# A change to a kernel

A Trainium2 kernel in raw Bass. Each change is traced through the code before it is run; then its result is given, and at the end why.

## The inputs

From the reference program:

~~~python
kernel_name = 'mk_seq_preln_d1_jaxref_r8_549cf1'
_drawn_inputs = setup_inputs
def setup_inputs(seed: int=0):
    np.random.seed(seed)
    _w = jnp.asarray
    def _L0_attn_setup():
        import jax, jax.numpy as jnp
        import numpy as np
        EPS = 1e-05
        HEADS = 16
        DIM_HEAD = 64
        SCALE = DIM_HEAD ** (-0.5)
        def _layernorm(x, g, b):
            mu = jnp.mean(x, axis=-1, keepdims=True)
            var = jnp.var(x, axis=-1, keepdims=True)
            return (x - mu) * jax.lax.rsqrt(var + EPS) * g + b
        key = jax.random.key(seed)
        ks = jax.random.split(key, 4)
        b, n, dim = (2, 256, 128)
        inner = HEADS * DIM_HEAD
        x = jax.random.normal(ks[0], (b, n, dim), dtype=jnp.float32)
        Wq = jax.random.normal(ks[1], (dim, inner), dtype=jnp.float32) * dim ** (-0.5)
        Wkv = jax.random.normal(ks[2], (dim, 2 * DIM_HEAD), dtype=jnp.float32) * dim ** (-0.5)
        Wo = jax.random.normal(ks[3], (inner, dim), dtype=jnp.float32) * inner ** (-0.5)
        return {'x': x, 'ln1_g': jnp.ones((dim,), jnp.float32), 'ln1_b': jnp.zeros((dim,), jnp.float32), 'Wq': Wq, 'Wkv': Wkv, 'Wo': Wo, 'ln2_g': jnp.ones((dim,), jnp.float32), 'ln2_b': jnp.zeros((dim,), jnp.float32)}
    _L0_attn_in = _L0_attn_setup()
    def _L0_ffn_setup():
        import jax, jax.numpy as jnp
        import numpy as np
        H = 128
        F = 512
        E = 8
        TOP_K = 2
        B, S = (1, 256)
        key = jax.random.key(seed)
        k0, k1, k2, k3 = jax.random.split(key, 4)
        hidden_states = jax.random.normal(k0, (B, S, H), dtype=jnp.float32)
        gate_w = jax.random.normal(k1, (E, H), dtype=jnp.float32) * 0.02
        gate_up_w = jax.random.normal(k2, (E, 2 * F, H), dtype=jnp.float32) * 0.02
        down_w = jax.random.normal(k3, (E, H, F), dtype=jnp.float32) * 0.02
        return {'hidden_states': hidden_states, 'gate_w': gate_w, 'gate_up_w': gate_up_w, 'down_w': down_w}
    _L0_ffn_in = _L0_ffn_setup()
    _d = {'L0_attn_x': _L0_attn_in['x'], 'L0_attn_ln1_g': _L0_attn_in['ln1_g'], 'L0_attn_ln1_b': _L0_attn_in['ln1_b'], 'L0_attn_Wq': _L0_attn_in['Wq'], 'L0_attn_Wkv': _L0_attn_in['Wkv'], 'L0_attn_Wo': _L0_attn_in['Wo'], 'L0_attn_ln2_g': _L0_attn_in['ln2_g'], 'L0_attn_ln2_b': _L0_attn_in['ln2_b'], 'L0_ffn_gate_w': _L0_ffn_in['gate_w'], 'L0_ffn_gate_up_w': _L0_ffn_in['gate_up_w'], 'L0_ffn_down_w': _L0_ffn_in['down_w']}
    _x0 = _d['L0_attn_x']
    _d['L0_attn_x'] = jax.random.normal(jax.random.fold_in(jax.random.key(seed), 1), (4, 512, 128), dtype=_x0.dtype)
    del _x0
    return _d
def setup_inputs(seed=0):
    import zlib
    import numpy as np
    out = dict(_drawn_inputs(seed))
    spreads = {'L0_attn_ln1_g': (1.0, 0.2),
     'L0_attn_ln1_b': (0.0, 0.1),
     'L0_attn_ln2_g': (1.0, 0.2),
     'L0_attn_ln2_b': (0.0, 0.1)}
    factors = {'L0_ffn_gate_w': 8.0, 'L0_ffn_gate_up_w': 8.0, 'L0_ffn_down_w': 8.0}
    for name, (base, spread) in spreads.items():
        noise = np.random.default_rng([zlib.crc32(name.encode()), seed]).standard_normal(out[name].shape)
        drawn = base * np.exp(spread * noise) if base else spread * noise
        out[name] = jnp.asarray(drawn.astype(out[name].dtype))
    for name, factor in factors.items():
        out[name] = (out[name] * factor).astype(out[name].dtype)
    return out
~~~

## The kernel

This version passes the check below. Parts that the changes do not touch are left out, as marked.

~~~python
from contextlib import ExitStack
import concourse.bass as bass
from concourse import mybir
F32 = mybir.dt.float32
F32R = mybir.dt.float32r
U32 = mybir.dt.uint32
ALU = mybir.AluOpType
ACT = mybir.ActivationFunctionType
AX_X = mybir.AxisListType.X
P = 128
HEADS = 16
DH = 64
EPS = 1e-5
UH = 8
UP = UH // 2
JT = 4
TOP_K = 2
Q_SLOTS = 10
# ... lines 19 to 22 left out
def attention_schedule(units):
    slots, lead = UH * JT, MAX_LEAD
    placed = []
    def place(slot, order, kind, u, a):
        placed.append((slot, order, (kind, u, a)))
    for n, kind in enumerate(IN_STEPS):
        place(FIRST_V_AT if kind in ("V", "VC") else -1000 + n, 4, kind, 0, 0)
        for b in range(1, units // 2):
            place(2 * slots * (b - 1) + IN_AT[n] + (LATER if b == 1 else 0), 4, kind, b, 0)
    for b in range(units // 2 - 1):
        at, lag = (AFTER_AT, 2) if b < units // 2 - 2 else (LATE_AFTER_AT, 0.25)
        for n, kind in enumerate(AFTER_STEPS):
            place(2 * slots * (b + 1) + at[n], 4, kind, b, 0)
        for n in range(TOP_K * JT if b < units // 2 - 2 else EARLY_SENDS):
            place(2 * slots * (b + 1) + at[AFTER_STEPS.index("PLACE")] + lag * n, 4.5, "SEND", b, n)
    for pair in range(units * UP):
        u, p = divmod(pair, UP)
        at = (-30, -11, *FIRST_Q_AT)[pair] if pair < 4 else 8 * pair - 19 - lead
        place(at, 3, "Q", u, p)
        place(at + 1, 3, "QHI", u, p)
        place(-8 if pair == 1 else at + 1, 4, "QLO", u, p)
        for jt in range(JT):
            place(8 * pair + PV_AT[jt], 2, "PV", u, p * JT + jt)
        place(8 * pair + PV_AT[-1] + 1, 1, "RAW", u, p)
    for n in range(units * slots):
        u, a = divmod(n, slots)
        place(n, 0, "EXP", u, a)
        place(n - 15 if n < 12 else (n - 12) // 2 if n < 32 else n - 16 - lead, 1, "MAX", u, a)
    for n, (head, _) in enumerate(shifts(units)):
        place(FIRST_SHIFT_AT[n] if n < 2 else JT * head - lead + 1, 3, "SHIFT", n, 0)
    for u in range(units):
        after = slots * (u + 1)
        if u < units - 1:
            place(after + SUM_AT[0], 5, "SUM", u, 0)
            place(after + SUM_AT[1], 5, "SUM", u, 1)
            for n, kind in enumerate(RECIP_STEPS):
# ... lines 59 to 65 stand in the diff
            for n, (kind, a) in enumerate(LAST_STEPS):
                place(after + LAST_SUM_AT[1] + 1, 9 + n, kind, u, a)
    return [step for _, _, step in sorted(placed, key=lambda entry: entry[:2])]
MAX_LEAD = 6
IN_STEPS = ("STAT0", "APPLY0", "XT", "XL", "K", "KL", "V", "VC")
IN_AT = (5, 13, 17, 17, 21, 22, 25, 26)
# ... lines 72 to 79 stand in the diff
LAST_SUM_AT = (-7, 4)
LAST_STEPS = (("SUMS", 0), ("SPREAD", 0), ("RECIP", 0), ("GATHER", 0), ("NORM", 0), ("NORM", 1), ("OUT", 0),
              ("NORM", 2), ("OUT", 1), ("NORM", 3), ("OUT", 2), ("OUT", 3))
FIRST_Q_AT = (-3, 3)
# ... lines 84 to 93 left out
ROW = P + 2
# ... lines 95 to 103 left out
def kernel_body(nc, x, ln1_g, ln1_b, wq, wkv, wo, ln2_g, ln2_b, gate_wT, gate_upT, downT,
                              eye, head_rows, sum_rows, low_parts, lower, out):
    NB, S, D = x.shape
    T = NB * S
    TPB = S // P
    E = gate_wT.shape[1]
    F = gate_upT.shape[2] // 2
    FC = F // P
    UNITS = NB * HEADS // UH
    PAIRS = HEADS // 2
    SCALE = float(DH) ** -0.5
    assert D == P and S == 4 * P and JT == TPB and UNITS == 2 * NB
# ... lines 116 to 127 left out
    steps = attention_schedule(UNITS)
# ... lines 129 to 131 left out
    with ExitStack() as whole:
        def sb(stack, name, shape, dt=F32):
            return stack.enter_context(nc.sbuf_tensor(name, shape, dt))
        def ps(stack, name, shape):
            return stack.enter_context(nc.psum_tensor(name, shape, F32))
        def sem(name):
            return whole.enter_context(nc.semaphore(name))
# ... lines 139 to 153 left out
        before = sb(whole, "before", [P, P])
# ... lines 155 to 185 left out
        steps_more = sb(whole, "steps_more", [P, E, JS])
        steps_old = sb(whole, "steps_old", [P, E, JS])
        lengths = sb(whole, "lengths", [P, 2 * E])
        ends = sb(whole, "ends", [P, 2 * E])
# ... lines 190 to 196 stand in the diff
        headsel = sb(whole, "headsel", [P, UP, P], F32R)
        sums = sb(whole, "sums", [P, S])
        spread = sb(whole, "spread", [P, SPREAD])
        rinv = sb(whole, "rinv", [P, SPREAD])
        halves = sb(whole, "halves", [P, 2, SPREAD], F32R)
        rhl = sb(whole, "rhl", [P, S], F32R)
        raw = sb(whole, "raw", [P, RAW_SLOTS, S])
        ao = sb(whole, "ao", [P, 2, S])
        wof = sb(whole, "wof", [P, PAIRS, P])
        q_ps = ps(whole, "q_ps", [P, S])
        pv_ps = ps(whole, "pv_ps", [P, S])
        sum_ps = ps(whole, "sum_ps", [P, S])
        y_ps = ps(whole, "y_ps", [P, S])
        assert (NB - 1) % 2 == 1 and E == EXPERTS and S % SLOT == 0
# ... lines 211 to 241 left out
        w_in = [sem(f"w_in{e}") for e in range(E)]
# ... lines 243 to 253 left out
        def link_pool(pool, ins):
            ins.then_inc(pool_own, 1)
            count["pool"] += 1
            pool.wait_ge(pool_own, count["pool"])
# ... lines 258 to 270 left out
        def ln_rsqrt(pool, twice=False):
# ... lines 272 to 279 left out
            nc.gpsimd.tensor_tensor(offset[:, :], neg_mean[:, :], rstd[:, :], ALU.mult).then_inc(ln_rstd, 1)
        def ln_apply(act, dst, src, tiles=range(TPB)):
# ... lines 282 to 321 left out
        def after_scalar(act, kind, b, bank):
            if b == LB and kind in ("YT", "YADD", "XNORM"):
                return
            if kind == "YT":
                act.wait_ge(y_turned, b + 1)
                nc.scalar.activation(z[:, :, :], bank[:, :].rearrange("p (t d) -> p t d", d=P),
                                     ACT.Copy).then_inc(z_ready, 1)
# ... lines 329 to 336 left out
            if kind == "X3T":
                act.wait_ge(x3_turned, b + 1)
                nc.scalar.activation(x3T[:, :], bank[:, :], ACT.Copy).then_inc(x3T_ready, 1)
                act.wait_ge(x3_ready, b + 1)
                nc.scalar.activation(xr[:, 1, :, 0:P], xr[:, 0, :, 0:P], ACT.Copy).then_inc(x3_copied, 1)
# ... lines 342 to 419 left out
        def after_vector(dve, kind, b, bank):
# ... lines 421 to 429 left out
            if kind == "CHOOSE0":
# ... lines 431 to 433 left out
                nc.vector.tensor_tensor(pr[:, :, :], logits, most[:, :].unsqueeze(2).broadcast_to([P, TPB, E]),
                                        ALU.subtract).then_inc(logit_less, 1)
# ... lines 436 to 548 left out
        def part_ends(dve, n):
            part = slice(n * E, (n + 1) * E)
            other = lengths[:, part].unsqueeze(1).broadcast_to([P, E, E])
            link(dve, nc.vector.tensor_tensor(cmp[:, n, :, :], other, tri[:, :, :], ALU.mult))
            link(dve, nc.vector.tensor_reduce(ends[:, part], cmp[:, n, :, :], AX_X, ALU.add))
            link(dve, nc.vector.tensor_tensor(ends[:, part], ends[:, part], lengths[:, part], ALU.add))
        def set_list(dve, first, count):
            link(dve, nc.vector.tensor_scalar(tile_j[:, 0:count], tile_j[:, 0:count], float(JS - 1), float(SLOT), ALU.min,
                                              ALU.mult))
            link(dve, nc.vector.scalar_tensor_tensor(out=tile_j[:, 0:count], in0=tile_e[:, 0:count], scalar=float(T),
                                                     in1=tile_j[:, 0:count], op0=ALU.mult, op1=ALU.add))
# ... lines 560 to 563 left out
        def list_rest(dve, kind):
            links = [P, REST, 2 * E]
            if kind == "LIST0":
                link(dve, nc.vector.tensor_reduce(more[:, :], steps_more[:, :, :], AX_X, ALU.add))
                link(dve, nc.vector.tensor_tensor(lengths[:, E:2 * E], more[:, :], starts[:, E:2 * E], ALU.subtract))
# ... lines 569 to 571 left out
            if kind == "LIST1":
# ... lines 573 to 575 left out
                link(dve, nc.vector.tensor_tensor(jumps[:, :], lengths[:, :], jumps[:, :], ALU.subtract))
                link(dve, nc.vector.tensor_scalar(second[:, :], tile_e[:, :], float(E) - 0.5, float(-E), ALU.is_gt, ALU.mult))
                link(dve, nc.vector.tensor_tensor(tile_e[:, :], tile_e[:, :], second[:, :], ALU.add))
            if kind == "LIST2":
                link(dve, nc.vector.tensor_tensor(passed[:, :, :], passed[:, :, :],
                                                  jumps[:, :].unsqueeze(1).broadcast_to(links), ALU.mult))
                link(dve, nc.vector.tensor_reduce(tile_j[:, :], passed[:, :, :], AX_X, ALU.add))
                link(dve, nc.vector.tensor_tensor(tile_j[:, :], places[:, :], tile_j[:, :], ALU.subtract))
                link(dve, nc.vector.tensor_tensor(tile_j[:, :], tile_j[:, :], starts[:, 0:1].broadcast_to([P, REST]),
                                                  ALU.add))
            if kind == "LIST3":
                set_list(dve, FIRST_TILES, REST)
        tile_expert = []
        def load_expert(pe, k):
            tile_expert.append(pe.value_load(tile_at[0:1, 0, k:k + 1], min_val=0, max_val=E - 1))
        def load_gate_up(sp, e):
            sp.dma_start(raw_w[:, e * 2 * F:(e + 1) * 2 * F], gate_upT[e]).then_inc(w_in[e], 16)
        def load_rows(sp, k, dst):
            at = sp.value_load(tile_at[0:1, 1, k:k + 1], min_val=0, max_val=(E + 1) * T - SLOT)
            sp.dma_start(dst, sorted_rows[bass.ds(at, SLOT), :]).then_inc(xs_in[tile_in(k)], 16)
        names = """wkv_in wq_in wo_in ones_set wkv_split wq_split headsel_set
# ... lines 597 to 608 stand in the diff
        vector_heads = [h for h in range(UNITS * UH) if vector_sums(h)]
        vec_sum = sem("vec_sum")
        def sums_done(eng, heads):
            eng.wait_ge(head_sum, sum(h < heads for h in gpsimd_heads))
            if any(h < heads for h in vector_heads):
                eng.wait_ge(vec_sum, sum(h < heads for h in vector_heads))
        def tail_vector(dve, kind, u, a):
            if kind == "RECIP":
                dve.wait_ge(spread_in, 32 * (u + 1))
                link(dve, nc.vector.reciprocal(rinv[:, :], spread[:, :]))
                if u >= 1:
                    dve.wait_ge(rhl_in, 32 * u)
                link(dve, nc.vector.tensor_copy(halves[:, 0, :], rinv[:, :]))
                nc.vector.tensor_tensor(halves[:, 1, :], rinv[:, :], halves[:, 0, :].bitcast(F32),
                                        ALU.subtract).then_inc(recip_done, 1)
            if kind == "NORM":
                k = u * UP + a
# ... lines 626 to 632 stand in the diff
            if kind == "SPREAD":
                sp.wait_ge(sums_copied, u + 1)
                if u >= 1:
                    sp.wait_ge(recip_done, u)
                for half in range(2):
                    sp.dma_start(spread[half * P // 2:(half + 1) * P // 2, :],
                                 sums[half:P:32, :]).then_inc(spread_in, 16)
            if kind == "GATHER":
                sp.wait_ge(recip_done, u + 1)
                if u >= 1:
                    sp.wait_ge(norm_mm, u * UP)
                else:
                    sp.wait_ge(consts_set, 1)
                for part in range(2):
                    sp.dma_start(rhl[part * LOW_ROW:part * LOW_ROW + UH, :].bitcast(F32),
                                 halves[:, part, :].bitcast(F32)).then_inc(rhl_in, 16)
        def tail_scalar(act, kind, u, a):
            if kind == "SUMS":
                act.wait_ge(sum_mm, 2 * (u + 1))
                if u >= 1:
                    act.wait_ge(spread_in, 32 * u)
                nc.scalar.activation(sums[:, :], sum_ps[:, :], ACT.Copy).then_inc(sums_copied, 1)
            if kind == "RAW":
                k = u * UP + a
                act.wait_ge(pv_mm, k + 1)
# ... lines 658 to 663 stand in the diff
                if b >= 1:
                    act.wait_ge(y_turned, b)
# ... lines 666 to 672 stand in the diff
                sums_done(pe, 4 * (k + 1))
                if a == 0 and u >= 1:
                    pe.wait_ge(ao_ready, u * UP)
                for i in range(4):
                    last = nc.tensor.matmul(sum_ps[32 * i:32 * i + 32, :],
                                            sumsel[:, a, :],
                                            psums[:, (4 * k + i) % SUM_SLOTS, :],
                                            start=(a == 0), stop=(a == 1), skip_group_check=True)
                last.then_inc(sum_mm, 1)
            if kind == "NORM":
                k = u * UP + a
                pe.wait_ge(rhl_in, 32 * (u + 1))
                if k >= 1:
                    pe.wait_ge(ao_ready, k)
                nc.tensor.matmul(sum_ps[:, :], headsel[:, a, :], rhl[:, :], start=True,
                                 stop=True).then_inc(norm_mm, 1)
# ... lines 689 to 706 stand in the diff
            xl = sb(att, "xl", [P, 2, S], F32R)
            wqh = sb(att, "wqh", [P, HEADS * DH], F32R)
            wql = sb(att, "wql", [P, HEADS * DH], F32R)
            gcol = sb(att, "gcol", [P, 1])
            bcol = sb(att, "bcol", [P, 1])
            xn = x3
            xnT = z[:, :, :].rearrange("p t d -> p (t d)")
            khh = sb(att, "khh", [P, 2, S], F32R)
            kly = sb(att, "kly", [P, 2, S], F32R)
            v = sb(att, "v", [P, 2, TPB, DH])
            wkh = sb(att, "wkh", [P, P], F32R)
            wkl = sb(att, "wkl", [P, P], F32R)
            wvh = sb(att, "wvh", [P, DH], F32R)
            wvl = sb(att, "wvl", [P, DH], F32R)
            less_max = sb(att, "less_max", [P, 2, 32], F32R)
            mrow = sb(att, "mrow", [32, 2, P], F32R)
            prob = sb(att, "prob", [P, 4, JT, S])
            fold = sb(att, "fold", [P, 2, S])
            blank = raw_w[:, 0:TPB * ROW].rearrange("p (t c) -> p t c", c=ROW)
            idle_rows = q_hm[:, Q_SLOTS - 1, :]
            wq_raw = prob[:, 0, 0:2, :].rearrange("p a s -> p (a s)")
            wk_raw = prob[:, 1, 0, 0:P]
            wv_raw = prob[:, 1, 0, P:P + DH]
            hs_raw = raw[:, RAW_SLOTS - 1, :].rearrange("p (u n) -> p u n", n=P)
            max_ps = ps(att, "max_ps", [P, 2, S])
            s_ps = ps(att, "s_ps", [P, 2, S])
# ... lines 733 to 738 left out
            block = att.enter_context(nc.Block())
            @block.sync
            def _(sp):
                sp.dma_start(x1[:, 0:TPB, :], x_t[0]).then_inc(x1_in[0], 16)
                for dst, src in ((ident[:, :], eye), (gcol[:, :], ln1_g.rearrange("(p o) -> p o", o=1)),
                                 (bcol[:, :], ln1_b.rearrange("(p o) -> p o", o=1)),
                                 (sumsel[:, :, :], sum_rows)):
                    sp.dma_start(dst, src).then_inc(consts_in, 16)
# ... lines 747 to 750 left out
                sp.dma_start(wof[:, :, :], wo.rearrange("(c p) n -> p c n", p=P)).then_inc(wo_in, 16)
                for half in range(2):
                    for part in range(2):
                        row = part * LOW_ROW + half * UH // 2
                        sp.dma_start(hs_raw[row:row + UH // 2, :, :],
                                     head_rows[half + 2 * part:P:32, :, :]).then_inc(hs_in, 16)
                for b in range(1, NB):
                    sp.dma_start(x1[:, b * TPB:(b + 1) * TPB, :], x_t[b]).then_inc(x1_in[b], 16)
                for dst, src in ((g2[:, :], ln2_g.partition_broadcast(P)), (b2[:, :], ln2_b.partition_broadcast(P)),
                                 (gw[:, :], gate_wT), (tri[:, :, :], lower)):
                    sp.dma_start(dst, src).then_inc(consts2_in, 16)
                for kind, u, a in steps:
                    tail_sync(sp, kind, u)
                    if kind == "SHIFT":
# ... lines 765 to 768 left out
                        for h in range(0, heads, 2):
                            slot = (head + h) % Q_SLOTS
                            first = (head % 4 + h) * JT
                            sp.dma_start(q_hm[DH:DH + 1, slot:slot + 2, :].bitcast(F32),
                                         mrow[first:first + 2 * JT, u % 2, :].bitcast(F32)).then_inc(mrow_in[u % 2], 16)
                        if u == 0:
                            sp.wait_ge(blank_set, 1)
                        for n in range(4 * u, min(4 * u + 4, FILLS)):
                            sp.dma_start(sorted_rows[n * S:(n + 1) * S, :].rearrange("(p r) c -> p r c", r=TPB),
# ... lines 778 to 784 stand in the diff
                for k in range(EARLY_ROWS):
                    load_rows(sp, k, xs_early[:, k, :])
            @block.gpsimd
            def _(pool):
                nc.gpsimd.memset(idle_rows.bitcast(F32), 0.0).then_inc(idle_set, 1)
                nc.gpsimd.memset(minus_half[:, :], -0.5).then_inc(half_set, 1)
                pool.wait_ge(half_set, 1)
                def split(raw_ap, high, low, done):
                    link_pool(pool, nc.gpsimd.tensor_scalar(high, raw_ap, 1.0, 1.0, ALU.mult, ALU.mult))
                    nc.gpsimd.tensor_tensor(low, raw_ap, high.bitcast(F32), ALU.subtract).then_inc(done, 1)
                def set_constants(pool):
                    link_pool(pool, nc.gpsimd.memset(blank[:, :, :], 0.0))
                    nc.gpsimd.memset(blank[:, :, P + 1].bitcast(U32), NOWHERE).then_inc(blank_set, 1)
                    link_pool(pool, nc.gpsimd.memset(ones[:, :], 1.0))
                    nc.gpsimd.affine_select(out=before[:, :], in_=ones[:, :], pattern=[[1, P]],
                                            compare_op=ALU.is_gt, fill=0.0, base=0, channel_multiplier=-1)
                    nc.gpsimd.iota(ids[:, :, :, :], pattern=[[S, NB], [T, TOP_K], [1, TPB]], base=0,
# ... lines 802 to 809 left out
                for kind, u, a in steps:
                    if kind == "STAT0":
                        ln_rsqrt(pool, twice=True)
                    if kind == "STAT0" and u == 0:
                        pool.wait_ge(wkv_in, 48)
                        split(wk_raw, wkh[:, :], wkl[:, :], wkv_split)
                        split(wv_raw, wvh[:, :], wvl[:, :], wkv_split)
                        pool.wait_ge(wq_in, 16)
                        for first, end in zip(WQ_PAIRS, WQ_PAIRS[1:]):
                            part = slice(first * P, end * P)
                            split(wq_raw[:, part], wqh[:, part], wql[:, part], wq_split)
                    if kind == "Q":
                        k = u * UP + a
                        pool.wait_ge(q_hi, 2 * (k + 1))
                        slots = slice(2 * k % Q_SLOTS, 2 * k % Q_SLOTS + 2)
                        nc.gpsimd.tensor_scalar(q_hm[0:DH, slots, :], q_hl[0:DH, slots, :].bitcast(F32),
                                                1.0, 1.0, ALU.mult, ALU.mult).then_inc(q_top, 1)
                        if k == 0:
                            link_pool(pool, nc.gpsimd.memset(headsel[:, :, :].bitcast(F32), 0.0))
                            link_pool(pool, nc.gpsimd.memset(rhl[:, :].bitcast(F32), 0.0))
                            pool.wait_ge(hs_in, 64)
                            for part in range(2):
                                held = slice(part * LOW_ROW, part * LOW_ROW + UH)
                                nc.gpsimd.tensor_scalar(headsel[held, :, :], hs_raw[held, :, :], 1.0, 1.0, ALU.mult,
                                                        ALU.mult).then_inc(headsel_set, 1)
                                pool.wait_ge(headsel_set, part + 1)
                            set_constants(pool)
                    if kind == "EXP" and a % JT == JT - 1:
                        head = u * UH + a // JT
                        if not vector_sums(head):
# ... lines 840 to 843 left out
                            nc.gpsimd.tensor_tensor(fold[:, :, :], prob[:, head % 4, 0:2, :],
                                                    prob[:, head % 4, 2:4, :], ALU.add).then_inc(prob_folded, 1)
                            pool.wait_ge(prob_folded, done + 1)
                            if head >= SUM_SLOTS:
# ... lines 848 to 853 stand in the diff
                                                ALU.subtract).then_inc(xl_ready, 1)
                    if (kind, u) == ("YT", 0) or (kind == "VC" and u >= 1):
                        add_offset(pool, u)
                    if kind in AFTER_STEPS:
# ... lines 858 to 861 left out
            def _(dve):
                nc.vector.memset(kly[DH:DH + 1, :, :].bitcast(F32), 1.0).then_inc(ones_set, 1)
                link(dve, nc.vector.memset(less_max[:, :, :].bitcast(F32), 0.0))
                for kind, u, a in steps:
# ... lines 866 to 869 left out
                    if (kind, u) == ("APPLY0", 0):
                        dve.wait_ge(ln_rstd, 1)
                        for t in range(TPB // 2, TPB):
                            last = nc.vector.tensor_scalar(xn[:, t, :], x1[:, t, :], neg_mean[:, t:t + 1],
                                                           rstd[:, t:t + 1], ALU.add, ALU.mult)
                        last.then_inc(xn_ready, 1)
                    if kind == "XT":
# ... lines 877 to 882 left out
                        nc.vector.tensor_scalar(xnT[:, :], q_ps[:, :], gcol[:, :], bcol[:, :], ALU.mult,
                                                ALU.add).then_inc(xnT_sb, 1)
                    if kind == "XL" and b == 0:
                        dve.wait_ge(xh_ready, 1)
                        nc.vector.tensor_tensor(xl[:, 0, :], xnT[:, :], xh[:, 0, :].bitcast(F32),
                                                ALU.subtract).then_inc(xl_ready, 1)
                    if kind == "KL":
                        dve.wait_ge(kh_ready, b + 1)
                        nc.vector.tensor_tensor(kly[0:DH, b % 2, :], k_bank(b)[0:DH, :],
                                                khh[0:DH, b % 2, :].bitcast(F32),
                                                ALU.subtract).then_inc(kl_ready, 1)
                    if kind == "QLO":
                        for hd in range(2):
                            h = 2 * (u * UP + a) + hd
                            dve.wait_ge(q_hi, h + 1)
                            nc.vector.tensor_tensor(q_hl[DH:P, h % Q_SLOTS, :], q_ps[DH * hd:DH * hd + DH, :],
                                                    q_hl[0:DH, h % Q_SLOTS, :].bitcast(F32),
                                                    ALU.subtract).then_inc(q_lo, 1)
# ... lines 901 to 912 left out
                    if kind == "SHIFT":
# ... lines 914 to 918 left out
                        for n in range(P // 32):
                            part = slice(32 * n, 32 * n + 32)
# ... lines 921 to 939 left out
            def _(act):
                for kind, u, a in steps:
# ... lines 942 to 947 left out
                    if kind == "XT":
                        act.wait_ge(xnT_sb, b + 1)
                        if b >= 2:
                            act.wait_ge(q_mm, (b - 1) * PAIRS)
                        nc.scalar.activation(xh[:, b % 2, :], xnT[:, :], ACT.Copy).then_inc(xh_ready, 1)
                    if kind == "K":
                        act.wait_ge(k_mm, b + 1)
                        nc.scalar.activation(khh[:, b % 2, :], k_bank(b)[:, :], ACT.Copy).then_inc(kh_ready, 1)
                    if kind == "VC":
                        act.wait_ge(v_mm, b + 1)
                        nc.scalar.activation(v[:, b % 2, :, :], q_ps[:, 0:TPB * DH].rearrange("p (t d) -> p t d", d=DH),
                                             ACT.Copy).then_inc(v_ready, 1)
                    if kind == "QHI":
# ... lines 961 to 964 left out
                        for hd in range(2):
                            nc.scalar.activation(q_hl[0:DH, (2 * k + hd) % Q_SLOTS, :], q_ps[DH * hd:DH * hd + DH, :],
                                                 ACT.Copy).then_inc(q_hi, 1)
# ... lines 968 to 987 left out
            def _(pe):
# ... lines 989 to 1004 left out
                for kind, u, a in steps:
# ... lines 1006 to 1049 left out
                    if kind == "EXP":
# ... lines 1051 to 1059 left out
                        if a % (2 * JT) == 0:
                            pe.wait_ge(q_top, u * UP + i // 2 + 1)
# ... lines 1062 to 1064 left out
                        slot = k // JT % Q_SLOTS
                        nc.tensor.matmul(s_ps[:, k % 2, :], khh[:, b % 2, keys], q_hl[:, slot, :],
                                         start=True, stop=False)
                        nc.tensor.matmul(s_ps[:, k % 2, :], kly[0:DH + 1, b % 2, keys],
                                         q_hm[0:DH + 1, slot, :],
                                         start=False, stop=True).then_inc(score_mm, 1)
                    if kind == "PV":
                        pair, jt = divmod(a, JT)
                        k = u * UP + pair
# ... lines 1074 to 1082 left out
                                                    stop=(jt == JT - 1))
                        if jt == JT - 1:
                            last.then_inc(pv_mm, 1)
                    if (kind, u, a) == ("SUM", last_unit, 1):
# ... lines 1087 to 1097 stand in the diff
            EOW = 16
            xs_first = sb(moe, "xs_first", [P, FIRST_TILES - EARLY_ROWS, ROW])
            xeh = sb(moe, "xeh", [P, 2, P], F32R)
            xel = sb(moe, "xel", [P, 2, P], F32R)
            xe = sb(moe, "xe", [P, 2, P])
            gl = sb(moe, "gl", [P, 2, F])
            ha = sb(moe, "ha", [P, 2, F])
            ht = sb(moe, "ht", [P, 2, F])
            spare = sb(moe, "spare", [P, 1])
            xs_rest = psums[:, :, :].rearrange("p k c -> p (k c)")[:, 0:REST * ROW].rearrange("p (k c) -> p k c", c=ROW)
            eow = raw[:, :, :].rearrange("p k c -> p (k c)")[:, 0:EOW * P].rearrange("p (k c) -> p k c", c=P)
            part_in = raw_w[:, 0:NB * TOP_K * S].rearrange("p (b n t d) -> p b n t d", b=NB, n=TOP_K, t=TPB)
            gate_ps = ps(moe, "gate_ps", [P, 2, F])
            up_ps = ps(moe, "up_ps", [P, 2, F])
# ... lines 1112 to 1114 left out
            def down_ps(k):
                return (y_ps if k >= TWO_BANKS and k % 2 else sum_ps)[:, 0:P]
            bank = y_ps
# ... lines 1118 to 1121 left out
            names = """wh_ready wd_in xt_mm xeh_ready xel_ready gate_mm up_mm gelu_done ha_ready ht_mm ht_ready
                eow_ready out_ready out_sent wl_ready wl_pool""".split()
# ... lines 1124 to 1132 left out
            ROW_SENDS = range(SEND_AT, SEND_AT + TOP_K * TPB * 2 // 3 + 1)
# ... lines 1134 to 1137 left out
            def results_due(k):
                due = 0
                for turn in range(3, k + 1):
                    step = 1
                    if turn in ROW_SENDS:
                        step = 0
                    elif turn >= ROW_SENDS.stop:
                        step = 1 + (turn - ROW_SENDS.stop) % 2
# ... lines 1146 to 1148 left out
            def low_gate_up(eng, e, done):
                eng.wait_ge(wh_ready, e + 1)
                cols = slice(e * GU, (e + 1) * GU)
                eng.tensor_tensor(wl[:, cols], raw_w[:, cols], wh[:, cols].bitcast(F32), ALU.subtract).then_inc(done, 1)
            def low_gate_up_pieces(pool, e):
                pool.wait_ge(wh_ready, e + 1)
                for n in range(2):
                    cols = slice(e * GU + n * F, e * GU + (n + 1) * F)
                    nc.gpsimd.tensor_tensor(wl[:, cols], raw_w[:, cols], wh[:, cols].bitcast(F32),
                                            ALU.subtract).then_inc(wl_pool, 1)
# ... lines 1159 to 1230 left out
            def _(dve):
                def x_low(k):
# ... lines 1233 to 1235 left out
                    nc.vector.tensor_tensor(xel[:, k % 2, :], xt_ps[:, :], xeh[:, k % 2, :].bitcast(F32),
                                            ALU.subtract).then_inc(xel_ready, 1)
                def hidden(k):
# ... lines 1239 to 1242 left out
                    nc.vector.tensor_tensor(ha[:, k % 2, :], up_ps[:, k % 2, :], gl[:, k % 2, :],
                                            ALU.mult).then_inc(ha_ready, 1)
                def weigh(k):
# ... lines 1246 to 1248 left out
                    nc.vector.tensor_scalar(eow[:, k % EOW, :], down_ps(k), rows(k)[:, P:P + 1], None,
                                            ALU.mult).then_inc(eow_ready, 1)
# ... lines 1251 to 1279 left out
            def _(act):
                def high_weights(e):
                    gate_up = slice(e * GU, (e + 1) * GU)
                    act.wait_ge(w_in[e], 16)
                    nc.scalar.activation(wh[:, gate_up], raw_w[:, gate_up], ACT.Copy).then_inc(wh_ready, 1)
                def x_high(k):
# ... lines 1286 to 1288 left out
                    nc.scalar.activation((xe if k < RAW_TILES else xeh)[:, k % 2, :], xt_ps[:, :],
                                         ACT.Copy).then_inc(xeh_ready, 1)
# ... lines 1291 to 1295 left out
                def take_turned(k):
# ... lines 1297 to 1299 left out
                    nc.scalar.activation(ht[:, k % 2, :], ht_ps[:, :], ACT.Copy).then_inc(ht_ready, 1)
# ... lines 1301 to 1334 left out
            def _(pe):
                def turn_in(k):
                    if k == 0:
                        pe.wait_ge(raw_ready, UNITS * UP)
# ... lines 1339 to 1353 left out
                def turn_hidden(k):
# ... lines 1355 to 1357 left out
                    for c in range(FC):
                        part = slice(c * P, (c + 1) * P)
                        last = nc.tensor.transpose(ht_ps[:, part], ha[:, k % 2, part], ident[:, :])
                    last.then_inc(ht_mm, 1)
                def down(k):
# ... lines 1363 to 1365 left out
                    else:
                        pe.wait_ge(ao_ready, UNITS * UP)
# ... lines 1368 to 1383 left out
                def up(k):
                    if k >= 2:
                        pe.wait_ge(ha_ready, k - 1)
                    times(up_ps[:, k % 2, :], k, F).then_inc(up_mm, 1)
# ... lines 1388 to 1394 left out
                for e in range(E):
                    pe.wait_ge(w_in[e], 16)
# ... lines 1397 to 1402 left out
                tail_tensor(pe, "NORM", last_unit, 0)
                gate(2)
                tail_tensor(pe, "NORM", last_unit, 1)
                tail_tensor(pe, "OUT", last_unit, 0)
                tail_tensor(pe, "NORM", last_unit, 2)
                turn_hidden(0)
                tail_tensor(pe, "OUT", last_unit, 1)
                tail_tensor(pe, "NORM", last_unit, 3)
                up(2)
                tail_tensor(pe, "OUT", last_unit, 2)
                tail_tensor(pe, "OUT", last_unit, 3)
# ... lines 1414 to 1443 left out
        for part in range(2):
# ... lines 1445 to 1464 left out
    data = {
        "x": plain("L0_attn_x"), "ln1_g": plain("L0_attn_ln1_g"), "ln1_b": plain("L0_attn_ln1_b"),
        "wq": plain("L0_attn_Wq"), "wkv": plain("L0_attn_Wkv"), "wo": plain("L0_attn_Wo"),
        "ln2_g": plain("L0_attn_ln2_g"), "ln2_b": plain("L0_attn_ln2_b"),
        "gate_wT": turned("L0_ffn_gate_w", 1, 0), "gate_upT": turned("L0_ffn_gate_up_w", 0, 2, 1),
        "downT": turned("L0_ffn_down_w", 0, 2, 1), **constants(),
# ... lines 1471 to 1480 left out
~~~

## The check

Each version is built for the chip and then run in the instruction-level simulator with its race detector on. The run must end, and the outputs must be finite and agree with the reference within bounds. A version can fail by a data race, a semaphore race, a deadlock, NaN or inf, wrong values, a read of memory that it has not written, or a refusal by the build. The simulator fills memory that was never written with NaN and refuses most reads of bytes that still belong to an earlier tile.

## Change 1, to the kernel above

~~~diff
--- before.py
+++ after.py
@@ -59,7 +59,10 @@
                 place(after + RECIP_AT[n], 5, kind, u, 0)
             for c in range(UP):
                 place(after + NORM_AT[c], 5, "NORM", u, c)
-                place(after + NORM_AT[c] + OUT_LAG, 5, "OUT", u, c)
+                if u < SPLIT_UNITS:
+                    place(after + HIGH_AT[c], 5, "HIGH", u, c)
+                    place(after + LOW_AT[c], 5, "LOW", u, c)
+                place(after + OUT_AT[c], 5, "OUT", u, c)
         else:
             for c, at in enumerate(LAST_SUM_AT):
                 place(after + at, 6, "SUM", u, c)
@@ -72,8 +75,13 @@
 AFTER_AT = (29, 30, 33, 45, 51, 52, 54, 54, 55, 57, 58, 60, 61, 63, 65, 67, 69, 84, 88, 92, 95)
 LATE_AFTER_AT = (29, 30, 33, 40, 45, 47, 48, 48, 49, 50, 52, 53, 54, 54.5, 55, 55, 56, 58, 59, 60, 61)
 PV_AT = (6, 8, 9, 11)
-NORM_AT = (14, 17, 19, 22)
-OUT_LAG = 5
+NORM_AT = (14, 16, 19, 21)
+HIGH_AT = (15, 17, 20, 22)
+LOW_AT = (18, 18, 22, 22)
+OUT_AT = (21, 23, 25, 27)
+HL_SLOTS = 3
+FIRST_WEIGHTS = 4
+SPLIT_UNITS = 6
 RECIP_STEPS = ("SUMS", "SPREAD", "RECIP", "GATHER")
 RECIP_AT = (6, 6, 9, 9)
 SUM_AT = (-7, 5)
@@ -190,7 +198,13 @@
         starts = sb(whole, "starts", [P, 2 * E + 1])
         jumps = sb(whole, "jumps", [P, 2 * E])
         second = sb(whole, "second", [P, REST])
-        raw_w = sb(whole, "raw_w", [P, E * 2 * F])
+        GU = 2 * F
+        with ExitStack() as split_units:
+            sb(split_units, "first_weights", [P, FIRST_WEIGHTS * GU])
+            woh = sb(split_units, "woh", [P, PAIRS, P], F32R)
+            hl = sb(split_units, "hl", [P, 2, HL_SLOTS, S], F32R)
+        raw_w = sb(whole, "raw_w", [P, E * GU])
+        assert PAIRS * P + 2 * HL_SLOTS * S == (E - FIRST_WEIGHTS) * GU
         xs_early = sb(whole, "xs_early", [P, EARLY_ROWS, ROW])
         psums = sb(whole, "psums", [P, SUM_SLOTS, S])
         sumsel = sb(whole, "sumsel", [P, 3, 32])
@@ -597,12 +611,12 @@
             x_turned xnT_sb xh_ready xl_ready k_mm kh_ready kl_ready v_mm v_ready
             q_mm q_hi q_lo q_top max_mm max_done mrow_ready score_mm exp_done
             pv_mm raw_ready prob_folded head_sum sum_mm recip_done norm_mm ao_ready
-            out_mm sums_copied spread_in rhl_in hs_in""".split()
+            out_mm sums_copied spread_in rhl_in hs_in ah_ready al_ready wo_split""".split()
         (wkv_in, wq_in, wo_in, ones_set, wkv_split, wq_split, headsel_set,
          x_turned, xnT_sb, xh_ready, xl_ready, k_mm, kh_ready, kl_ready, v_mm, v_ready,
          q_mm, q_hi, q_lo, q_top, max_mm, max_done, mrow_ready, score_mm, exp_done,
          pv_mm, raw_ready, prob_folded, head_sum, sum_mm, recip_done, norm_mm, ao_ready,
-         out_mm, sums_copied, spread_in, rhl_in, hs_in) = [sem(n) for n in names]
+         out_mm, sums_copied, spread_in, rhl_in, hs_in, ah_ready, al_ready, wo_split) = [sem(n) for n in names]
         def vector_sums(head):
             return head // UH == last_unit and head % UH in VECTOR_HEADS
         gpsimd_heads = [h for h in range(UNITS * UH) if not vector_sums(h)]
@@ -626,7 +640,10 @@
                 dve.wait_ge(norm_mm, k + 1)
                 dve.wait_ge(raw_ready, k + 1)
                 if k >= 2:
-                    dve.wait_ge(out_mm, k - 1)
+                    if k - 2 < SPLIT_UNITS * UP:
+                        dve.wait_ge(al_ready, k - 1)
+                    else:
+                        dve.wait_ge(out_mm, k - 1)
                 nc.vector.tensor_tensor(ao[:, k % 2, :], sum_ps[:, :], raw[:, k % RAW_SLOTS, :],
                                         ALU.mult).then_inc(ao_ready, 1)
         def tail_sync(sp, kind, u):
@@ -658,6 +675,13 @@
                 if k >= RAW_SLOTS:
                     act.wait_ge(ao_ready, k - RAW_SLOTS + 1)
                 nc.scalar.activation(raw[:, k % RAW_SLOTS, :], pv_ps[:, :], ACT.Copy).then_inc(raw_ready, 1)
+            if kind == "HIGH":
+                k = u * UP + a
+                act.wait_ge(ao_ready, k + 1)
+                if k >= HL_SLOTS:
+                    act.wait_ge(out_mm, k - HL_SLOTS + 1)
+                nc.scalar.activation(hl[:, 0, k % HL_SLOTS, :], ao[:, k % 2, :],
+                                     ACT.Copy).then_inc(ah_ready, 1)
             if kind == "OUT" and (u * UP + a) % PAIRS == PAIRS - 1:
                 b = (u * UP + a) // PAIRS
                 act.wait_ge(out_mm, PAIRS * (b + 1))
@@ -666,7 +690,7 @@
                 if b >= 1:
                     act.wait_ge(logit_mm, b)
                 nc.scalar.activation(yT[:, :], y_ps[:, :], ACT.Copy).then_inc(y_ready, 1)
-        def tail_tensor(pe, kind, u, a):
+        def tail_tensor(pe, kind, u, a, wol=None):
             b = u // 2
             if kind == "SUM":
                 k = 2 * u + a
@@ -689,18 +713,29 @@
             if kind == "OUT":
                 k = u * UP + a
                 c = k % PAIRS
-                pe.wait_ge(ao_ready, k + 1)
                 if k == 0:
                     pe.wait_ge(wo_in, 16)
                 if c == 0 and b >= 1:
                     pe.wait_ge(y_ready, b)
-                nc.tensor.matmul(y_ps[:, :], wof[:, c, :], ao[:, k % 2, :], start=c == 0,
-                                 stop=c == PAIRS - 1).then_inc(out_mm, 1)
+                slot = k % HL_SLOTS
+                if u >= SPLIT_UNITS:
+                    pe.wait_ge(ao_ready, k + 1)
+                    nc.tensor.matmul(y_ps[:, :], wof[:, c, :], ao[:, k % 2, :], start=c == 0,
+                                     stop=c == PAIRS - 1).then_inc(out_mm, 1)
+                else:
+                    pe.wait_ge(wo_split, min(k, PAIRS - 1) + 1)
+                    pe.wait_ge(ah_ready, k + 1)
+                    nc.tensor.matmul(y_ps[:, :], woh[:, c, :], hl[:, 0, slot, :], start=c == 0, stop=False)
+                    nc.tensor.matmul(y_ps[:, :], wol[:, c, :], hl[:, 0, slot, :], start=False, stop=False)
+                    pe.wait_ge(al_ready, k + 1)
+                    nc.tensor.matmul(y_ps[:, :], woh[:, c, :], hl[:, 1, slot, :], start=False,
+                                     stop=c == PAIRS - 1).then_inc(out_mm, 1)
         last_pv = max(n for n, step in enumerate(steps) if step[0] == "PV")
-        tail_steps = [step for step in steps[last_pv:] if step[0] in ("RAW", *RECIP_STEPS, "NORM", "OUT")]
+        tail_steps = [step for step in steps[last_pv:] if step[0] in ("RAW", *RECIP_STEPS, "NORM", "HIGH", "LOW", "OUT")]
         assert all(step in tail_steps or step[0] in ("PV", "SUM") for step in steps[last_pv:])
         steps = [step for step in steps if step not in tail_steps]
         with ExitStack() as att:
+            wol = sb(att, "wol", [P, PAIRS, P], F32R)
             q_hl = sb(att, "q_hl", [P, Q_SLOTS, S], F32R)
             q_hm = sb(att, "q_hm", [P, Q_SLOTS, S], F32R)
             xh = sb(att, "xh", [P, 2, S], F32R)
@@ -778,7 +813,11 @@
                                          blank[:, :, :]).then_inc(rows_filled, 16)
                     if kind == "V" and u == NB - 1:
                         sp.wait_ge(rows_filled, 16 * FILLS)
-                        for e in range(E):
+                        for e in range(FIRST_WEIGHTS):
+                            load_gate_up(sp, e)
+                    if (kind, u, a) == ("OUT", SPLIT_UNITS - 1, UP - 1):
+                        sp.wait_ge(out_mm, SPLIT_UNITS * UP)
+                        for e in range(FIRST_WEIGHTS, E):
                             load_gate_up(sp, e)
                 sp.wait_ge(tiles_ready, 1)
                 sp.wait_ge(rows_sent, 16 * TOP_K * TPB * (LB - 1))
@@ -848,6 +887,23 @@
                                 pool.wait_ge(sum_mm, (head - SUM_SLOTS) // 4 + 1)
                             nc.gpsimd.tensor_tensor(psums[:, head % SUM_SLOTS, :], fold[:, 0, :], fold[:, 1, :],
                                                     ALU.add).then_inc(head_sum, 1)
+                        if 2 <= head < 2 + PAIRS:
+                            if head == 2:
+                                pool.wait_ge(wo_in, 16)
+                            part = head - 2
+                            link_pool(pool, nc.gpsimd.tensor_scalar(woh[:, part, :], wof[:, part, :], 1.0, 1.0, ALU.mult,
+                                                                    ALU.mult))
+                            nc.gpsimd.tensor_tensor(wol[:, part, :], wof[:, part, :], woh[:, part, :].bitcast(F32),
+                                                    ALU.subtract).then_inc(wo_split, 1)
+                    if kind == "LOW":
+                        k = u * UP + a
+                        slot = k % HL_SLOTS
+                        if k >= HL_SLOTS:
+                            pool.wait_ge(out_mm, k - HL_SLOTS + 1)
+                        pool.wait_ge(ao_ready, k + 1)
+                        pool.wait_ge(ah_ready, k + 1)
+                        nc.gpsimd.tensor_tensor(hl[:, 1, slot, :], ao[:, k % 2, :], hl[:, 0, slot, :].bitcast(F32),
+                                                ALU.subtract).then_inc(al_ready, 1)
                     if kind == "XL" and u >= 1:
                         pool.wait_ge(xh_ready, u + 1)
                         nc.gpsimd.tensor_tensor(xl[:, u % 2, :], xnT[:, :], xh[:, u % 2, :].bitcast(F32),
@@ -1087,11 +1143,11 @@
                         pe.wait_ge(tiles_ready, 1)
                         for k in range(OPEN):
                             load_expert(pe, k)
-                    tail_tensor(pe, kind, u, a)
+                    tail_tensor(pe, kind, u, a, wol)
                     if kind in AFTER_STEPS:
                         after_tensor(pe, kind, u, q_ps)
         with ExitStack() as moe:
-            GU, DN = 2 * F, FC * P
+            DN = FC * P
             wh = sb(moe, "wh", [P, E * GU], F32R)
             wl = sb(moe, "wl", [P, E * GU], F32R)
             wd = sb(moe, "wd", [P, E * DN])
~~~

### Trace

1. Hunks in order.
 - Schedule: `HIGH` and `LOW` steps for u < 6, and `OUT` at `OUT_AT[c]`.
 - Constants: new NORM, HIGH, LOW and OUT slots, `HL_SLOTS = 3`, `FIRST_WEIGHTS = 4`, `SPLIT_UNITS = 6`.
 - Allocation: `woh` and `hl` are laid under `raw_w` through a closed stack.
 - Semaphores: `ah_ready`, `al_ready`, `wo_split`.
 - Vector NORM: its wait before rewriting `ao`.
 - Scalar: HIGH copies `ao` to `hl[:, 0]`.
 - Tensor: OUT becomes three F32R matmuls into `y_ps` for u < 6. The tail filter and `wol` in `att` follow.
 - Sync: weight loads split at expert 4.
 - GpSimd: the `wo` split, then LOW into `hl[:, 1]`.
 - Call site passes `wol`; `GU` moves outward.

2. Overlay size. E = 8, F = 512, GU = 1024. `first_weights` takes 4096 words, `woh` 8·128 = 1024 and `hl` 2·3·512 = 3072. The last two sum to 4096 = (8 − 4)·1024, so the assert holds. If the closed stack returns its space and `raw_w` starts at the same base, `woh` and `hl` cover words 4096 to 8191, which are experts 4 to 7. `blank` is `raw_w[:, 0:520]`, and `part_in` is 4·2·512 = 4096 words, so it ends exactly at the border. Neither touches the new tensors.

3. Who overwrites the overlay, and when? Experts 0 to 3 load at V of batch 3 and touch only the first half. Experts 4 to 7 load after `sp.wait_ge(out_mm, SPLIT_UNITS * UP)`, value 24. The 24th increment is OUT k = 23, the last split unit's final matmul. The tensor engine completes matmuls in program order, as the Trainium skill's page "TensorE: Matmul & The Clock Gate" states, so all reads of `woh` and `hl` are finished. Scalar writes of `hl` reach that matmul through `ah_ready`, GpSimd writes through `al_ready`, and the `woh` writes and GpSimd's own read of `woh` through `wo_split` 8. The DMA therefore has an ordered path from every earlier access. All eight `w_in` semaphores still get one 16 each, and `act.wait_ge(w_in[e], 16)` guards the printed later read.

4. Does the sync queue block something that the 24th OUT needs? The load sits at slot 192 + 27 = 219. Unit 5's SPREAD and GATHER sit at 198 and 201, before it; unit 6's begin at 230. Batch 3's V is at 128 + 25 = 153. Nothing that OUT 23 needs is later on this queue in the printed lines.

5. Step order within one unit, relative to its end: NORM0 14, HIGH0 15, NORM1 16, HIGH1 17, LOW0 and LOW1 18, NORM2 19, HIGH2 20, OUT0 and NORM3 21, HIGH3, LOW2 and LOW3 22, OUT1 23, OUT2 25, OUT3 27. Could NORM2 wait for a later LOW? For k = 2 vector needs `al_ready` 1, given by LOW0 at 18. For k = 3 it needs 2, from LOW1 at 18. For k = 4 it needs 3, from the previous unit's LOW2. Every producer is placed earlier.

6. The `hl` ring. HIGH3 needs `out_mm` 1, from OUT0 at 21. HIGH4 needs 2 and HIGH5 needs 3, both from unit 0. LOW3 needs 1. At k = 23, HIGH needs `out_mm` 21, which is OUT k = 20 at slot 21 against HIGH3 at 22. Slot 23 % 3 = 2 was last used by k = 20, so the count matches the reader. No cycle here: OUT0 itself needs `ah_ready` and `al_ready` of its own k only.

7. The `ao` ring of two. The old reader was only the matmul; the new readers are scalar HIGH and GpSimd LOW. LOW waits `ah_ready` k+1 before it runs, so `al_ready` k−1 proves that both readers of index k−2 ended. For k = 24 and 25 the branch `k - 2 < 24` asks for `al_ready` 23 and 24; 24 is the final total, so it is reachable. For k = 26 it asks for `out_mm` 25, the direct matmul of k = 24. The changeover is correct on both sides.

8. The weight split. GpSimd runs it for heads 2 to 9, each at EXP slot 4h+3, so slots 11 to 39. OUT k = 0 is at 32 + 21 = 53 and needs `wo_split` 1; k = 7 is at 91 and needs 8. For k ≥ 8 the wait stays 8. `wo_in` is awaited at head 2, before the first `wof` read. `link_pool` waits between writing and reading `woh`. The engine touches SBUF only, so its lack of a PSUM port does not matter. The tensor engine's own `wof` reads at k ≥ 24 follow its `wo_in` wait at k = 0.

9. Can GpSimd's new waits close a loop? LOW waits on `ao_ready`, which needs NORM at an earlier slot, GATHER at 9 and RAW at latest 8·(4u+3)+12, before the unit's NORM. GpSimd's older wait on `sum_mm` depends on `SUM_SLOTS`, in a line left out. Sum group 2u sits at 32u+25 and its reusing head at 32u+3+4·`SUM_SLOTS`; six or more slots keep the order, and the value itself is not printed. The tensor engine already waited for `head_sum`, so this link between the queues is old.

10. Accumulation in `y_ps`. Only the first matmul of c = 0 has `start`, and the final one of c = 7 has `stop`. Per c the terms are woh·hi, wol·hi and woh·low; only wol·low, the product of two residuals, is missing. Batches 0 to 2 cover u = 0 to 5 wholly and batch 3 uses the fp32 form, so no group mixes the two. `c == 0 and b >= 1` still waits `y_ready`. The scalar copy still waits 8(b+1) increments, one per k. The last OUT stays at +27, ahead of `AFTER_AT[0]` = 29.

11. `sum_ps` sharing. NORM on the tensor engine waits `ao_ready` k, and the next SUM at +25 waits `ao_ready` u·UP. NORM3 moved from 22 to 21, so it is still before it.

12. Tail filter. The last PV is at 8·31+11 = 259, and unit 6's OUT3 is at 224 + 27 = 251. No HIGH or LOW comes near, the assert keeps holding, and the tail's `wol=None` is never indexed because u = 7. Whether scalar calls `tail_scalar` for every kind is in left-out lines; RAW, SUMS and OUT already pass through it.

13. Space and semaphores. `wol` adds 8·128·4 = 4096 bytes per partition, in `att`; the overlay adds none. The full total cannot be formed, since many `whole` tensors are left out, so a refusal for space remains open. Three semaphores join; each has a single incrementing engine and rises monotonically.

14. Forecast. The riskiest new access is the DMA of experts 4 to 7 over `woh` and `hl`, closed by `sp.wait_ge(out_mm, SPLIT_UNITS * UP)`. Next is vector's rewrite of `ao`, closed by `al_ready`. Neither leaves a gap; the residual doubts are the 4 KiB and the unseen dispatch lines. A pass is expected.

Verdict before the run: it passes the check (chance of passing: 84 in 100).

### Result

The version passed the check. It also gave the right result on a Trainium2 chip.

## Why change 1 passed

A near version read memory that it had not written, or went out of bounds:

~~~text
RuntimeError: Attempt to read data for sbuf tensor raw_w (id: 95) accessed memory that's potentially conflicting with
  - raw_first (line 142, 
~~~

From that version to this one (the hunks that bear on the fault; 4 others are left out):

~~~diff
--- before.py
+++ after.py
@@ -199,4 +199,11 @@
         jumps = sb(whole, "jumps", [P, 2 * E])
         second = sb(whole, "second", [P, REST])
+        GU = 2 * F
+        with ExitStack() as split_units:
+            sb(split_units, "first_weights", [P, FIRST_WEIGHTS * GU])
+            woh = sb(split_units, "woh", [P, PAIRS, P], F32R)
+            hl = sb(split_units, "hl", [P, 2, HL_SLOTS, S], F32R)
+        raw_w = sb(whole, "raw_w", [P, E * GU])
+        assert PAIRS * P + 2 * HL_SLOTS * S == (E - FIRST_WEIGHTS) * GU
         xs_early = sb(whole, "xs_early", [P, EARLY_ROWS, ROW])
         psums = sb(whole, "psums", [P, SUM_SLOTS, S])
@@ -596,6 +603,6 @@
         def load_expert(pe, k):
             tile_expert.append(pe.value_load(tile_at[0:1, 0, k:k + 1], min_val=0, max_val=E - 1))
-        def load_gate_up(sp, e, dst):
-            sp.dma_start(dst, gate_upT[e]).then_inc(w_in[e], 16)
+        def load_gate_up(sp, e):
+            sp.dma_start(raw_w[:, e * 2 * F:(e + 1) * 2 * F], gate_upT[e]).then_inc(w_in[e], 16)
         def load_rows(sp, k, dst):
             at = sp.value_load(tile_at[0:1, 1, k:k + 1], min_val=0, max_val=(E + 1) * T - SLOT)
@@ -730,12 +736,5 @@
         steps = [step for step in steps if step not in tail_steps]
         with ExitStack() as att:
-            GU = 2 * F
-            raw_first = sb(att, "raw_first", [P, FIRST_WEIGHTS * GU])
-            with ExitStack() as split_units:
-                woh = sb(split_units, "woh", [P, PAIRS, P], F32R)
-                hl = sb(split_units, "hl", [P, 2, HL_SLOTS, S], F32R)
-            raw_late = sb(att, "raw_late", [P, (E - FIRST_WEIGHTS) * GU])
             wol = sb(att, "wol", [P, PAIRS, P], F32R)
-            assert PAIRS * P + 2 * HL_SLOTS * S == (E - FIRST_WEIGHTS) * GU
             q_hl = sb(att, "q_hl", [P, Q_SLOTS, S], F32R)
             q_hm = sb(att, "q_hm", [P, Q_SLOTS, S], F32R)
@@ -816,9 +815,9 @@
                         sp.wait_ge(rows_filled, 16 * FILLS)
                         for e in range(FIRST_WEIGHTS):
-                            load_gate_up(sp, e, raw_first[:, e * GU:(e + 1) * GU])
+                            load_gate_up(sp, e)
                     if (kind, u, a) == ("OUT", SPLIT_UNITS - 1, UP - 1):
                         sp.wait_ge(out_mm, SPLIT_UNITS * UP)
-                        for n in range(E - FIRST_WEIGHTS):
-                            load_gate_up(sp, FIRST_WEIGHTS + n, raw_late[:, n * GU:(n + 1) * GU])
+                        for e in range(FIRST_WEIGHTS, E):
+                            load_gate_up(sp, e)
                 sp.wait_ge(tiles_ready, 1)
                 sp.wait_ge(rows_sent, 16 * TOP_K * TPB * (LB - 1))
~~~

The easiest place to break is the memory that the expert weights share with the split operands. `woh` and `hl` live in a stack closed before `raw_w = sb(whole, "raw_w", [P, E * GU])`. Given that the space is returned, they lie under experts 4 to 7: 1024 + 3072 = 4096 columns.

Two things keep this right. The time is kept by `sp.wait_ge(out_mm, SPLIT_UNITS * UP)`, value 24, reached only after the last split matmul. The name is kept by `load_gate_up`, which writes `raw_w` itself, so bytes last used as `woh` or `hl` are rewritten as `raw_w` before the reads behind `act.wait_ge(w_in[e], 16)`.

The near version loaded the weights into `raw_first` and `raw_late`, while the message shows a read through a tensor named `raw_w`. Where that version allocated `raw_w` is in a hunk left out. None of its printed weight loads wrote `raw_w`. The message refuses exactly this: a read of `raw_w` whose bytes conflict with `raw_first`. The list is cut off, so whether further entries follow is not shown.

The rule, from the check's text and the message, is that for most reads in the simulator a tensor's bytes must be written under its own name before it is read, even where another name put the right data at that address. Whether the near version would give right values on a chip is not run. This version did.

The trace in hindsight. Step 3 decided it, with the overlay size of step 2: the late load waits for `out_mm` 24, after every use of `woh` and `hl`. The trace gave the order but never asked under which name the weights are written and read, which is the near version's fault.

Step 6 is false in "needs `ah_ready` and `al_ready` of its own k only". That OUT also waits for `wo_split`, for `wo_in` at k = 0, and for `y_ready` b where c = 0 and b ≥ 1. Its conclusion of no cycle stands.

Steps 9, 12 and 13 rested on left-out lines: `SUM_SLOTS`, the scalar dispatch and the space total. The pass settles them: no deadlock, HIGH is dispatched, and the 4096 bytes of `wol` fit. Step 2's return of the closed stack's space was an assumption of the trace.

To carry over. When a buffer is laid over scratch tensors or moved between allocation stacks, check both that the overwriting load waits for the last scratch reader, and that the final reads use the same tensor name the load wrote.
